# A change to a kernel

A Trainium2 kernel in Tile. Each change is traced through the code before it is run; then its result is given, and at the end why.

## The inputs

From the reference program:

~~~python
kernel_name = 'mk_flamingo_gated_d2_seqx_r2_5f9576'
~~~

The reference program's inputs, by name, type and shape:

~~~text
x: float32 [8, 100, 512]
ctx_1024: float32 [8, 722, 512]
mask_BxS2_ik0: int32 [8, 722]
g_xattn: float32 [2]
g_ffn: float32 [2]
L0_xattn_Wq: float32 [512, 512]
L0_xattn_bq: float32 [512]
L0_xattn_Wk: float32 [512, 512]
L0_xattn_bk: float32 [512]
L0_xattn_Wv: float32 [512, 512]
L0_xattn_bv: float32 [512]
L0_ffn_w1_w: float32 [2048, 512]
L0_ffn_w1_s: float32 [2048]
L0_ffn_w2_w: float32 [2048, 512]
L0_ffn_w2_s: float32 [2048]
L0_ffn_h1_w: float32 [2048, 2048]
L0_ffn_h1_s: float32 [2048]
L0_ffn_h2_w: float32 [2048, 2048]
L0_ffn_h2_s: float32 [2048]
L0_ffn_w3_w: float32 [512, 2048]
L0_ffn_w3_s: float32 [512]
L1_xattn_Wq: float32 [512, 512]
L1_xattn_bq: float32 [512]
L1_xattn_Wk: float32 [512, 512]
L1_xattn_bk: float32 [512]
L1_xattn_Wv: float32 [512, 512]
L1_xattn_bv: float32 [512]
L1_xattn_Wo: float32 [512, 512]
L1_xattn_bo: float32 [512]
L1_ffn_w_gate: float32 [2048, 512]
L1_ffn_w_up: float32 [2048, 512]
L1_ffn_w_down: float32 [512, 2048]
~~~

## The kernel

This version passes the check below. Parts that the changes do not touch are left out, as marked.

~~~python
import math
from contextlib import ExitStack
import concourse.bass as bass
import concourse.tile as tile
from concourse import mybir
from concourse._compat import with_exitstack
from concourse.masks import make_identity
F32 = mybir.dt.float32
F32R = mybir.dt.float32r
BF16 = mybir.dt.bfloat16
FP8 = mybir.dt.float8e4
I32 = mybir.dt.int32
U16 = mybir.dt.uint16
AF = mybir.ActivationFunctionType
ALU = mybir.AluOpType
AX = mybir.AxisListType
PSUM = bass.MemoryType.PSUM
ET = mybir.EngineType
ORDERED = {ET.PE, ET.DVE, ET.Activation, ET.Pool, ET.SP}
B, S, D = 8, 100, 512
SK = 722
H, W = 16, 32
T = B * S
P = 128
KC = D // P
HID = 2048
HC = HID // P
HALF = SK // 2
PARTS = [(0, 384), (384, SK - 384)]
KEYS = [(c * P, min(P, SK - c * P)) for c in range((SK + P - 1) // P)]
NK = len(KEYS)
TH, BH = T // 2, B // 2
EPS = 1e-5
MASK_C = 10000.0
MAGIC = 12582912.0
LOWEST = -3.0e38
MM = 1.0 / 600
def flow(tc: tile.TileContext, a: dict, out: bass.AP, verdict):
    nc = tc.nc
    short = verdict is not None
    top = ExitStack()
    top.enter_context(tc.manual_schedule(engines=ORDERED))
    def pool(es, name, bufs=1, side="left", **kw):
        name = name if short else name + "_all"
        return es.enter_context(
            tc.tile_pool(name=name, bufs=bufs, side=side, reuse_waits="tile", **kw)
        )
    const = pool(top, "const")
    small = pool(top, "small", 4)
    rows = pool(top, "rows", 2)
    kv_even = pool(top, "kv_even")
    wts = pool(top, "wts", 4)
    xts = pool(top, "xts")
    ps_sc = pool(top, "ps_sc", 4, space=PSUM)
    ps_p = pool(top, "ps_p", 2, space=PSUM)
    ps_t = pool(top, "ps_t", 2, space=PSUM)
    rooms = {}
    def load(name, shape, tag, home=const, src=None):
        t = home.tile(shape, F32, tag=tag, name=tag)
        nc.sync.dma_start(t, a[name] if src is None else src)
        return t
    def weights(src, shape, name):
        t = wts.tile(shape, F32, tag="w", name=name)
        nc.sync.dma_start(t, src)
        return t
    def four(tag, dtype=F32):
        return [xts.tile([P, TH], dtype, tag=f"{tag}{c}", name=f"{tag}{c}") for c in range(KC)]
    state = {"fill": iter(()), "owed": 0.0}
    def take(us):
        state["owed"] += us
        while state["owed"] > 0:
            spent = next(state["fill"], None)
            if spent is None:
                state["owed"] = 0.0
                return
            state["owed"] -= spent
    def refill(made):
        state["fill"] = made
        state["owed"] = 0.0
    mv = const.tile([S, B, 2], F32, tag="mv", name="mv")
    def ln_stats(b):
        st = small.tile([S, 6], F32, tag="st", name="st")
        nc.vector.bn_stats(st, x[:, b, :])
        nc.vector.bn_aggr(mv[:, b, :], st)
    def ln_rstd(b0, b1):
        n = b1 - b0
        v = small.tile([S, n], F32, tag="ln_v", name="ln_v")
        nc.vector.tensor_scalar_add(v, mv[:, b0:b1, 1], EPS)
        r = small.tile([S, n], F32, tag="ln_r", name="ln_r")
        nc.gpsimd.tensor_tensor(r, v, root[:, :n], ALU.pow)
        u = small.tile([S, n], F32, tag="ln_u", name="ln_u")
# ... lines 92 to 94 left out
        rstd = small.tile([S, n], F32, tag="ln_rstd", name="ln_rstd")
        nc.vector.tensor_mul(rstd, r, u)
        return rstd
    def ln_apply(dst, b, rstd):
        nc.vector.tensor_scalar(dst, x[:, b, :], mv[:, b, 0:1], rstd, ALU.subtract, ALU.mult)
    def ln_turned(h):
        rstd = ln_rstd(h * BH, (h + 1) * BH)
        def normal(i):
            xn = rows.tile([S, D], F32, tag="row", name="xn")
            ln_apply(xn, h * BH + i, rstd[:, i : i + 1])
            return xn
        xn = normal(0)
        yield None, None
        for i in range(BH):
            pt = ps_t.tile([P, KC, S], F32, tag="pst", name="ps_xn")
# ... lines 110 to 115 left out
    def load_ctx(i, part):
        k0, kn = PARTS[part]
        t = rooms["ctx"].tile([P, KC, PARTS[0][1]], F32, tag="ctxT", name=f"ctxT{i}_{part}")
        nc.sync.dma_start(t[:, :, :kn], a["ctxT"][i % B][:, :, k0 : k0 + kn])
        ctx_tiles[i, part] = t
    def projections(i, wk, wv, bk, more):
        home = rooms["kv_odd"] if i % 2 else kv_even
        kT = home.tile([P, KC, SK], F32, tag="kT", name=f"kT{i}")
        v = home.tile([P, NK, D], F32, tag="v", name=f"v{i}")
        if more:
            load_ctx(i + 1, 0)
        def make():
            for part, (k0, kn) in enumerate(PARTS):
                cT = ctx_tiles.pop((i, part))
                for oc in range(KC):
                    ps = ps_p.tile([P, 512], F32, tag="ps", name="ps_k")
                    for c in range(KC):
                        nc.tensor.matmul(
                            ps[:, :kn],
                            wk[:, c, oc * P : (oc + 1) * P],
                            cT[:, c, :kn],
                            start=(c == 0),
                            stop=(c == KC - 1),
                        )
                        if c == KC - 1:
                            nc.scalar.activation(
                                kT[:, oc, k0 : k0 + kn],
                                ps[:, :kn],
                                AF.Identity,
                                bias=bk[:, oc : oc + 1],
                            )
                        yield kn * MM
                for kc, (r0, rn) in enumerate(KEYS):
                    if not k0 <= r0 < k0 + kn:
                        continue
                    ps = ps_p.tile([P, 512], F32, tag="ps", name="ps_v")
                    for c in range(KC):
                        nc.tensor.matmul(
                            ps[:rn, :],
                            cT[:, c, r0 - k0 : r0 - k0 + rn],
                            wv[:, c, :],
                            start=(c == 0),
                            stop=(c == KC - 1),
                        )
                        if c == KC - 1:
                            nc.vector.tensor_copy(v[:rn, kc, :], ps[:rn, :])
                        yield D * MM
                if more and part == 0:
                    load_ctx(i + 1, 1)
        return kT, v, make()
    def queries(h, wq, bq, xT, dst):
        for cols, pt in ln_turned(h):
            if pt is not None:
                for c in range(KC):
                    nc.vector.tensor_copy(xT[c][:, cols], pt[:, c, :])
            yield
        for oc in range(KC):
            ps = ps_t.tile([P, 512], F32, tag="pst", name="ps_q")
            for c in range(KC):
                nc.tensor.matmul(
                    ps[:, :TH],
                    wq[:, c, oc * P : (oc + 1) * P],
                    xT[c],
                    start=(c == 0),
                    stop=(c == KC - 1),
                )
            nc.vector.tensor_scalar(
                dst[oc], ps[:, :TH], bq[:, oc : oc + 1], 1.0 / math.sqrt(W), ALU.add, ALU.mult
            )
            yield
    def turned_room():
        return [
            rooms["pT"].tile([P, TH], F32, tag="pT", name="xT", bufs=6) for _ in range(KC)
        ]
    def attention(layer, kv, follow, qT, bias_of, between, wo, bv, bo, pick):
        gate = tg[:S, layer : layer + 1]
        def scores(b, oc, h, kT, bias, ps, m2):
# ... lines 193 to 195 left out
            for j in range(4):
                rs = slice(j * W, (j + 1) * W)
                t = ps_sc.tile([P, 512], F32, tag="sc", name="sc")
# ... lines 199 to 217 left out
        def exponents(oc, ps, m2, sums):
            negm = small.tile([S, 4], F32, tag="negm", name="negm")
# ... lines 220 to 230 left out
        def turn(ps, c, vector):
            k0, kn = KEYS[c]
            bank = ps_t.tile([P, 512], F32, tag="pst", name="ps_pT")
            pt = bank[:, : 4 * S].rearrange("p (j s) -> p j s", j=4)
            for j in range(4):
                nc.tensor.transpose(pt[:kn, j, :], ps[j][:, k0 : k0 + kn], ident[:S, :S])
            sb = rooms["pT"].tile([P, 4, S], F32, tag="pT", name="pT", bufs=6)
            if vector and c % 2 == 0:
                nc.vector.tensor_copy(sb[:kn], pt[:kn])
            else:
                nc.scalar.copy(sb[:kn], pt[:kn])
            return sb, bank[:, 4 * S : 5 * S]
        def values(oc, v, pT, o, oT):
            for c, (k0, kn) in enumerate(KEYS):
                for j in range(4):
                    cols = slice((4 * oc + j) * W, (4 * oc + j + 1) * W)
                    nc.tensor.matmul(
                        o[j * W : (j + 1) * W, :],
                        v[:kn, c, cols],
                        pT[c][:kn, j, :],
                        start=(c == 0),
                        stop=(c == NK - 1),
                    )
            nc.vector.tensor_copy(oT[:, oc, :], o)
        def finish(b, oT, sums):
            rinv = small.tile([S, H], F32, tag="rinv", name="rinv")
            nc.vector.reciprocal(rinv, sums)
            yield
            if wo is None:
                pt = ps_t.tile([P, 512], F32, tag="pst", name="ps_ob")
# ... lines 261 to 263 left out
                t = rows.tile([S, D], F32, tag="row", name="t")
# ... lines 265 to 271 left out
            else:
                pr = ps_t.tile([P, 512], F32, tag="pst", name="ps_rT")
                nc.tensor.transpose(pr[:H, :S], rinv, ident[:S, :S])
                yield
                rT = small.tile([H, S], F32, tag="rT", name="rT")
                nc.vector.tensor_copy(rT, pr[:H, :S])
                yield
                pt = ps_t.tile([P, KC, S], F32, tag="pst", name="ps_r")
# ... lines 280 to 284 left out
                ps = ps_t.tile([P, 512], F32, tag="pst", name="ps_wo")
                for c in range(KC):
                    nc.tensor.matmul(
                        ps[:S, :], oT[:, c, :], wo[:, c, :], start=(c == 0), stop=(c == KC - 1)
                    )
                yield
                t = rows.tile([S, D], F32, tag="row", name="t")
                nc.vector.tensor_add(t, ps[:S, :], bo)
            yield
            nc.vector.scalar_tensor_tensor(x[:, b, :], t, gate, x[:, b, :], ALU.mult, ALU.add)
            ln_stats(b)
        held = None
        exps = ending = iter(())
        def settle():
            b0, oc0, v0, ps0, oT0, sums0 = held
            vector = layer == 0 or b0 < B - 1
            got = []
            for c in range(NK):
                got.append(turn(ps0, c, vector))
                take(0.74)
                if c in (0, 2, 4):
                    next(exps, None)
            values(oc0, v0, [g[0] for g in got], got[NK - 2][1], oT0)
            if oc0 < KC - 1:
                return iter(())
            end = finish(b0, oT0, sums0)
            next(end)
            return end
        nxt = kv
        for b in range(B):
            for _ in state["fill"]:
                pass
            kT, v = nxt[:2]
            nxt = follow(b)
            refill(nxt[2])
            bias = bias_of(b)
            sums = small.tile([S, H], F32, tag="sums", name="sums")
            oT = rooms["oT"].tile([P, KC, S], F32, tag="oT", name="oT")
            for oc in range(KC):
                ps = [rooms["p"].tile([S, SK], F32, tag="p", name="p") for _ in range(4)]
                m2 = small.tile([S, 4, 2], F32, tag="m2", name="m2")
                scores(b, oc, 0, kT, bias, ps, m2)
                for i in range(5):
                    next(exps, None)
                    take(0.66)
                    if i:
                        next(ending, None)
                for _ in exps:
                    pass
                scores(b, oc, 1, kT, bias, ps, m2)
                exps = exponents(oc, ps, m2, sums)
                for _ in range(3):
                    take(0.73)
                    next(ending, None)
                for _ in ending:
                    pass
                next(exps)
                between(b, oc)
                if held is not None:
                    ending = settle()
                held = (b, oc, v, ps, oT, sums)
        def last():
            for _ in exps:
                yield
            take(1.5)
            for _ in settle():
                yield
        return last()
    WT = F32R if short else F32
    COST = TH / 2400 * (1 if short else 4) + 0.016
    def block(src, shape, name):
        w = wts.tile(shape, WT, tag="w", name=name)
        nc.gpsimd.dma_start(w, src)
        return w
    def split(two, cols, src):
        if short:
            nc.scalar.copy(two[0][:, cols], src)
            nc.vector.tensor_sub(two[1][:, cols], src, two[0][:, cols].bitcast(F32))
        else:
            nc.scalar.copy(two[0][:, cols], src)
    HI_LO = (("xa", "xc"), ("xb", "xa")) if short else (("xa",), ("xb",))
    def normalised(h, tags):
        xs = list(zip(*[four(t, WT) for t in tags]))
        for cols, pt in ln_turned(h):
            if pt is not None:
                for c in range(KC):
                    split(xs[c], cols, pt[:, c, :])
            yield xs
    def product(acc, w, ins):
        for c, two in enumerate(ins):
            for k, part in enumerate(two):
                nc.tensor.matmul(
                    acc[:, :TH],
                    w[:, c, :],
                    part,
                    start=(c == 0 and k == 0),
                    stop=(c == len(ins) - 1 and k == len(two) - 1),
                )
                if (c, k) < (len(ins) - 1, len(two) - 1):
                    yield COST
    def feed_forward(hf, xs, sets, early_work, side_work, before_down, after_down):
        everything = slice(0, TH)
        def parts(home, oc):
            tags = ("hi", "lo") if short else ("hi",)
            return [
                home(oc).tile([P, TH], WT, tag=f"{t}{oc}", name=f"{t}{oc}") for t in tags
            ]
        h = []
        for op in range(HC // 2):
            w = block(a["w12"][op], [P, 2, 2, KC, P], "w12")
            for j in range(2):
                oc = 2 * op + j
                acc = []
                for m in range(2):
                    acc.append(ps_sc.tile([P, 512], F32, tag="sc", name="ps_h"))
                    yield from product(acc[m], w[:, m, j, :, :], xs)
                    if m == 0:
                        g = rows.tile([P, TH], F32, tag="g", name="g")
# ... lines 403 to 406 left out
                nc.vector.scalar_tensor_tensor(
                    g, acc[1][:, :TH], scales["w2_s"][:, oc : oc + 1], g, ALU.mult, ALU.mult
                )
                two = parts(sets[0], oc)
                split(two, everything, g)
                h.append(two)
                yield COST
        for layer, m in enumerate(("h1", "h2")):
            outs = []
            for oc in range(HC):
                w = block(a[m + "_w"][oc], [P, HC, P], m)
                acc = ps_sc.tile([P, 512], F32, tag="sc", name="ps_h")
                yield from product(acc, w, h)
                g = rows.tile([P, TH], F32, tag="g", name="g")
                nc.scalar.activation(
                    g, acc[:, :TH], AF.Gelu, scale=scales[m + "_s"][:, oc : oc + 1]
                )
                two = parts(sets[1 + layer], oc)
                split(two, everything, g)
                outs.append(two)
                next((early_work, side_work)[layer], None)
                yield COST
            h = outs
            for _ in (early_work, side_work)[layer]:
                pass
        before_down()
        yT = four("xc")
        for oc in range(KC):
            w = wts.tile([P, HC // KC, KC, P], WT, tag="w", name="w3")
            for q in range(HC // KC):
                nc.gpsimd.dma_start(w[:, q], a["w3_w"][q][:, :, oc * P : (oc + 1) * P])
            acc = ps_sc.tile([P, 512], F32, tag="sc", name="ps_w3")
            yield from product(acc, w.rearrange("p q c o -> p (q c) o"), h)
            nc.scalar.activation(yT[oc], acc[:, :TH], AF.Identity, scale=s3g[:, oc : oc + 1])
            yield COST
        after_down()
        for i in range(BH):
            pt = ps_t.tile([P, 512], F32, tag="pst", name="ps_y")
            for oc in range(KC):
                nc.tensor.transpose(
                    pt[:S, oc * P : (oc + 1) * P], yT[oc][:, i * S : (i + 1) * S], ident
                )
            yield 0.34
            b = hf * BH + i
            nc.vector.tensor_add(x[:, b, :], x[:, b, :], pt[:S, :])
            ln_stats(b)
    def inspections():
        blocks = [a["w12"][i].rearrange("p a b c d -> p (a b c d)") for i in range(HC // 2)]
        blocks += [a[m][i].rearrange("p a b -> p (a b)") for m in ("h1_w", "h2_w") for i in range(HC)]
        blocks += [a["w3_w"][i].rearrange("p a b -> p (a b)") for i in range(HC // KC)]
        n = HID // 2
        blocks = [src[:, h * n : (h + 1) * n] for src in blocks for h in range(2)]
        home = rooms["seen"]
        seen = home.tile([P, n], I32, tag="seen", name="seen")
        part = home.tile([P, n], I32, tag="part", name="part")
        nc.gpsimd.memset(seen, 0)
        def fetch(src):
            w = home.tile([P, n], F32, tag="w_seen", name="w_seen", bufs=2)
            nc.gpsimd.dma_start(w, src)
            return w
        w_next = fetch(blocks[0])
        for i in range(len(blocks)):
            w = w_next
            if i + 1 < len(blocks):
                w_next = fetch(blocks[i + 1])
            low = w.bitcast(U16).rearrange("p (n two) -> p n two", two=2)[:, :, 0]
            nc.gpsimd.tensor_copy(part, low)
            nc.gpsimd.tensor_tensor(seen, seen, part, ALU.add)
            yield
        worst = small.tile([P, 1], F32, tag="worst", name="worst")
        nc.vector.reduce_max(worst, seen, axis=AX.X)
        pt = ps_t.tile([P, 512], F32, tag="pst", name="ps_seen")
        nc.tensor.transpose(pt[:1, :P], worst, ident)
        most = small.tile([1, 1], F32, tag="most", name="most")
        nc.vector.reduce_max(most, pt[:1, :P], axis=AX.X)
        nc.vector.tensor_scalar_min(verdict, most, 1.0)
        yield
    quant = {}
    def mean_weights():
        for name in ("w_gate", "w_up", "w_down"):
            sums8 = small.tile([P, 8], F32, tag="w_sums", name="w_sums")
            for q in range(4):
                w = weights(a[name][q], [P, HID], name)
                yield
                for h in range(2):
                    cols = slice(h * HID // 2, (h + 1) * HID // 2)
                    i = 2 * q + h
                    nc.scalar.activation(
                        w[:, cols], w[:, cols], AF.Abs, accum_out=sums8[:, i : i + 1]
                    )
            yield
            row = small.tile([P, 1], F32, tag="w_row", name="w_row")
            nc.vector.reduce_sum(row, sums8, axis=AX.X)
            tot = ps_t.tile([P, 512], F32, tag="pst", name="ps_mean")
            nc.tensor.matmul(tot[:, 0:1], ones, row, start=True, stop=True)
            mean = const.tile([P, 1], F32, tag=name + "_m", name=name + "_m")
            nc.vector.tensor_scalar(mean, tot[:, 0:1], 1.0 / (D * HID), 1e-5, ALU.mult, ALU.max)
            inv = const.tile([P, 1], F32, tag=name + "_i", name=name + "_i")
            nc.vector.reciprocal(inv, mean)
            quant[name] = mean, inv
    def quantise_weights():
        for name in ("w_gate", "w_up", "w_down"):
            wq = rooms["q"].tile([P, 4, HID], FP8, tag=name, name=name + "_q")
            quant[name] += (wq,)
            for q in range(4):
                w = weights(a[name][q], [P, HID], name)
                yield
                nc.gpsimd.tensor_scalar(w, w, quant[name][1], MAGIC, ALU.mult, ALU.add)
                nc.gpsimd.tensor_scalar(w, w, MAGIC, -1.0, ALU.subtract, ALU.max)
                nc.gpsimd.tensor_scalar_min(w, w, 1.0)
                nc.gpsimd.tensor_copy(wq[:, q, :], w, saturate=False)
        mg, mu, md = (quant[name][0] for name in ("w_gate", "w_up", "w_down"))
        k = [const.tile([P, 1], F32, tag=f"q_k{i}", name=f"q_k{i}") for i in range(3)]
        nc.vector.tensor_scalar_mul(k[0], mg, 0.5 / 127.0)
        nc.vector.tensor_scalar(k[1], mu, k[0], 1.0 / 127.0, ALU.mult, ALU.mult)
        nc.vector.tensor_scalar(k[2], md, tg[:, 3:4], 1.0 / 127.0, ALU.mult, ALU.mult)
        quant["k"] = k
    factors = const.tile([S, B, 3], F32, tag="factors", name="factors")
    turned_rows = {}
    def quantised_tokens(b0, b1):
        for b in range(b0, b1):
            k = quant["k"]
            rstd = ln_rstd(b, b + 1)
            xn = rows.tile([S, D], F32, tag="row", name="xn4")
            ln_apply(xn, b, rstd)
            am = small.tile([S, 1], F32, tag="q_am", name="q_am")
            nc.vector.reduce_max(am, xn, axis=AX.X, apply_absolute_value=True)
            nc.vector.tensor_scalar_max(am, am, 1e-5)
            s = small.tile([S, 1], F32, tag="q_s", name="q_s")
            nc.vector.reciprocal(s, am)
            nc.vector.tensor_scalar_mul(s, s, 127.0)
            nc.vector.tensor_scalar(xn, xn, s, MAGIC, ALU.mult, ALU.add)
            xq = rows.tile([S, D], BF16, tag="g", name="xq")
            nc.vector.tensor_scalar(xq, xn, MAGIC, 127.0, ALU.subtract, ALU.min)
            f = factors[:, b, :]
            nc.vector.tensor_mul(f[:, 0:1], am, k[0][:S])
            nc.vector.tensor_scalar(f[:, 1:2], am, am, k[1][:S], ALU.mult, ALU.mult)
            nc.vector.tensor_scalar_mul(f[:, 2:3], f[:, 1:2], 127.0)
            yield
            pt = ps_t.tile([P, 8, S], BF16, tag="pst", name="ps_xq")
            for c in range(KC):
                nc.tensor.transpose(pt[:, c, :], xq[:, c * P : (c + 1) * P], ident_bf[:S, :S])
            if b // 2 not in turned_rows:
                turned_rows[b // 2] = xts.tile(
                    [P, 2, KC, S], BF16, tag=f"xb{b // 2}", name="xqT"
                )
            nc.scalar.copy(turned_rows[b // 2][:, b % 2], pt[:, :KC, :])
    def hidden_rows(b):
        xqT = turned_rows[b // 2][:, b % 2]
        h = wts.tile([S, HID], F32, tag="w", name="hid")
        m4 = small.tile([S, 4], F32, tag="q_m4", name="q_m4")
        for oc in range(HID // 512):
            cols = slice(oc * 512, (oc + 1) * 512)
            acc = []
            for name, home, tag in (("w_gate", ps_sc, "sc"), ("w_up", ps_p, "ps")):
                ps = home.tile([P, 512], F32, tag=tag, name="ps_gu")
                acc.append(ps)
                for c in range(KC):
                    nc.tensor.matmul(
                        ps[:S, :],
                        xqT[:, c, :],
                        quant[name][2][:, c, cols],
                        start=(c == 0),
                        stop=(c == KC - 1),
# ... lines 571 to 573 left out
                if len(acc) == 1:
                    g = rows.tile([S, 512], F32, tag="row", name="g4")
                    nc.scalar.activation(g, ps[:S, :], AF.Tanh, scale=factors[:, b, 0:1])
                    yield STEP
            nc.vector.scalar_tensor_tensor(g, g, 1.0, acc[0][:S, :], ALU.add, ALU.mult)
            nc.vector.tensor_mul(h[:, cols], g, acc[1][:S, :])
            nc.vector.reduce_max(
                m4[:, oc : oc + 1], h[:, cols], axis=AX.X, apply_absolute_value=True
            )
            yield STEP
        return h, m4
    STEP = D / 2400 + 0.002
    def quantised_hidden(b, h, m4, engine):
        am = small.tile([S, 1], F32, tag="q_am", name="q_am")
        nc.vector.reduce_max(am, m4, axis=AX.X)
        nc.vector.tensor_scalar(am, am, factors[:, b, 1:2], 1e-5, ALU.mult, ALU.max)
        s = small.tile([S, 1], F32, tag="q_s", name="q_s")
        nc.vector.reciprocal(s, am)
        nc.vector.tensor_mul(s, s, factors[:, b, 2:3])
        fd = small.tile([S, 1], F32, tag="fd", name="fd")
        nc.vector.tensor_mul(fd, am, quant["k"][2][:S])
        hq = rooms["q2"].tile([S, HID], BF16, tag="hq", name="hq", bufs=2)
        engine.tensor_scalar(h, h, s, MAGIC, ALU.mult, ALU.add)
        engine.tensor_scalar(hq, h, MAGIC, 127.0, ALU.subtract, ALU.min)
        return hq, fd
    def down_rows(b, hq, fd):
        hqT = rooms["q2"].tile([P, HC, S], BF16, tag="hqT", name="hqT", bufs=2)
        for q in range(2):
            pt = ps_t.tile([P, 8, S], BF16, tag="pst", name="ps_hq")
            for c in range(8):
                k = q * 8 + c
                nc.tensor.transpose(pt[:, c, :], hq[:, k * P : (k + 1) * P], ident_bf[:S, :S])
            nc.scalar.copy(hqT[:, q * 8 : (q + 1) * 8, :], pt)
            yield 0.5
        ps = ps_p.tile([P, 512], F32, tag="ps", name="ps_down")
        for c in range(HC):
            nc.tensor.matmul(
                ps[:S, :],
                hqT[:, c, :],
                quant["w_down"][2][:, c // KC, (c % KC) * D : (c % KC + 1) * D],
                start=(c == 0),
                stop=(c == HC - 1),
            )
            if c < HC - 1:
                yield STEP
        y = rows.tile([S, D], F32, tag="row", name="y4")
        nc.vector.scalar_tensor_tensor(y, ps[:S, :], fd, x[:, b, :], ALU.mult, ALU.add)
        nc.sync.dma_start(out[b], y)
        yield STEP
    def ffn_quantised():
        held = None
        for b in range(B - 1):
            h, m4 = yield from hidden_rows(b)
            now = quantised_hidden(b, h, m4, nc.gpsimd)
            if held is not None:
                yield from down_rows(b - 1, *held)
            held = now
        yield from down_rows(B - 2, *held)
    left, right = ExitStack(), ExitStack()
    if short:
        rooms["seen"] = pool(left, "seen")
    masks = pool(left, "masks", 2)
    rooms["ctx"] = pool(left, "ctx0", 3)
    rooms["kv_odd"] = pool(right, "kv_odd0", side="right")
    rooms["p"] = pool(right, "p0", 8, side="right")
    rooms["pT"] = pool(right, "pT0", side="right")
    rooms["oT"] = pool(right, "oT0", 2, side="right")
    wk = weights(a["L0_Wk"], [P, KC, D], "wk0")
    load_ctx(0, 0)
    wv = weights(a["L0_Wv"], [P, KC, D], "wv0")
    load_ctx(0, 1)
    x = const.tile([S, B, D], F32, tag="x", name="x")
    nc.sync.dma_start(x, a["x"])
    wq = weights(a["L0_Wq"], [P, KC, D], "wq0")
    bk = load("L0_bk", [P, KC], "bk0")
    bq = load("L0_bq", [P, KC], "bq0")
    bv = load(None, [S, D], "brow", const, a["L0_bv"].partition_broadcast(S))
    gates = const.tile([P, 4], F32, tag="gates", name="gates")
    nc.sync.dma_start(gates[:, 0:2], a["g_xattn"].partition_broadcast(P))
    nc.sync.dma_start(gates[:, 2:4], a["g_ffn"].partition_broadcast(P))
    ident = const.tile([P, P], F32, tag="ident", name="ident")
    make_identity(nc, ident)
    ident_bf = const.tile([P, P], BF16, tag="ident_bf", name="ident_bf")
    nc.vector.tensor_copy(ident_bf, ident)
    ones = const.tile([P, P], F32, tag="ones", name="ones")
    nc.vector.memset(ones, 1.0)
    zero = const.tile([S, 1], F32, tag="zero", name="zero")
    nc.vector.memset(zero, 0.0)
    root = const.tile([S, BH], F32, tag="root", name="root")
    nc.vector.memset(root, -0.5)
    tg = const.tile([P, 4], F32, tag="tg", name="tg")
# ... lines 665 to 667 left out
    def mask_bias(b):
        mf = masks.tile([S, SK], F32, tag="mask", name="mask")
        mi = mf.bitcast(I32)
        nc.sync.dma_start(mi, a["mask"][b : b + 1, :].partition_broadcast(S))
        nc.vector.tensor_copy(mf, mi)
        mm = small.tile([S, 1], F32, tag="mask_m", name="mask_m")
        nc.vector.reduce_max(mm, mf, axis=AX.X)
        nc.vector.tensor_scalar(mf, mf, mm, MASK_C, ALU.subtract, ALU.mult)
        return mf
    inspected = inspections() if short else iter(())
    biases = {}
    kv = projections(0, wk, wv, bk, True)
    refill(kv[2])
    take(9.0)
    qT = [four("xa"), four("xb")]
    for h in range(2):
        for _ in queries(h, wq, bq, turned_room(), qT[h]):
            take(1.6)
    biases[0] = mask_bias(0)
    wk1 = weights(a["L1_Wk"], [P, KC, D], "wk1")
    bk1 = load("L1_bk", [P, KC], "bk1")
    later = {}
    def follow0(b):
        if b + 1 < B:
            return projections(b + 1, wk, wv, bk, True)
        later["kv"] = projections(B, later["wk"], later["wv"], bk1, False)
        return later["kv"]
    entering = iter(())
    def between0(b, oc):
        nonlocal entering
        for _ in range(3):
            next(inspected, None)
        if oc == 1 and b + 1 < B:
            biases[b + 1] = mask_bias(b + 1)
        if b == 0 and oc == 1:
            later["wk"] = wk1
            later["wv"] = weights(a["L1_Wv"], [P, KC, D], "wv1")
        if (b, oc) == (B - 2, KC - 1):
            entering = normalised(0, HI_LO[0])
        if (b, oc) >= (B - 2, KC - 1):
            later["xs"] = next(entering)
    ending = attention(0, kv, follow0, qT, lambda b: biases[b], between0, None, bv, None, None)
    for _ in inspected:
        pass
    for _ in state["fill"]:
        pass
    left.close()
    scales = {k: load(k, [P, HC], k) for k in ("w1_s", "w2_s", "h1_s", "h2_s")}
    s3g = load(None, [P, KC], "s3", const, a["w3_s"].rearrange("o (c p) -> p (o c)", p=P))
    nc.vector.tensor_scalar_mul(s3g, s3g, tg[:, 2:3])
    homes = {(1, 0): pool(left, "hidden1a")}
    def home_1(oc):
        return homes[1, 2 * oc // HC]
    def home_2(oc):
        return homes[2, 0]
    def nothing():
        pass
    def second_tokens():
        for later["xs"] in normalised(1, HI_LO[1]):
            yield
    refill(
        feed_forward(
            0,
            later["xs"],
            (home_1, home_2, home_1),
            mean_weights(),
            second_tokens(),
            nothing,
            nothing,
        )
    )
    for _ in ending:
        take(1.1)
    right.close()
    homes[1, 1] = pool(left, "hidden1b")
    homes[2, 0] = pool(right, "hidden2", side="right")
    for _ in state["fill"]:
        pass
    second = {}
    def second_queries():
        wq = weights(a["L1_Wq"], [P, KC, D], "wq1")
        bq = load("L1_bq", [P, KC], "bq1")
        second["q"] = wq, bq
        second["qT"] = [four("xb")]
        yield from queries(0, wq, bq, four("xc"), second["qT"][0])
    def make_room():
        left.close()
        rooms["p"] = pool(left, "p1", 8)
        rooms["ctx"] = pool(ctx1, "ctx1", 3)
        for part in range(2):
            load_ctx(B + 1, part)
        second["wk"] = weights(a["L1_Wk"], [P, KC, D], "wk1")
        second["wv"] = weights(a["L1_Wv"], [P, KC, D], "wv1")
    def make_more_room():
        right.close()
        rooms["kv_odd"] = pool(right, "kv_odd1", side="right")
        rooms["pT"] = pool(right, "pT1", side="right")
        rooms["oT"] = pool(right, "oT1", 2, side="right")
        rooms["q"] = pool(right, "q", side="right")
    ctx1 = ExitStack()
    refill(
        feed_forward(
            1,
            later["xs"],
            (home_2, home_1, home_2),
            iter(()),
            second_queries(),
            make_room,
            make_more_room,
        )
    )
    for _ in state["fill"]:
        pass
    wo = weights(a["L1_Wo"], [P, KC, D], "wo1")
    bv = rows.tile([S, D], F32, tag="row", name="bv1")
    nc.sync.dma_start(bv, a["L1_bv"].partition_broadcast(S))
    bo = load(None, [S, D], "brow", const, a["L1_bo"].partition_broadcast(S))
    pick = []
    def output_bias():
        for g in range(2):
            t = xts.tile([H, 2, 4, W], F32, tag=f"xc{g}", name="pick")
            nc.vector.tensor_copy(
                t,
                ident[:H, g * 8 : (g + 1) * 8]
                .rearrange("p (c j) -> p c j", c=2)
                .unsqueeze(3)
                .to_broadcast([H, 2, 4, W]),
            )
            pick.append(t)
        pt = ps_t.tile([P, KC, S], F32, tag="pst", name="ps_bvT")
        for c in range(KC):
            nc.tensor.transpose(pt[:, c, :], bv[:, c * P : (c + 1) * P], ident[:S, :S])
        bvr = rooms["pT"].tile([P, KC, S], F32, tag="pT", name="bvr", bufs=6)
        nc.vector.tensor_copy(bvr, pt)
        take(0.7)
        ps = ps_t.tile([P, 512], F32, tag="pst", name="ps_bv")
        for c in range(KC):
            nc.tensor.matmul(
                ps[:S, :], bvr[:, c, :], wo[:, c, :], start=(c == 0), stop=(c == KC - 1)
            )
        nc.vector.tensor_add(bo, ps[:S, :], bo)
    def follow1(b):
        if b + 1 < B:
            return projections(B + b + 1, second["wk"], second["wv"], bk1, b + 2 < B)
        ctx1.close()
        rooms["q2"] = pool(left, "q2")
        return None, None, ffn_quantised()
    quantised = quantise_weights()
    def between1(b, oc):
        if (b, oc) == (0, 0):
            second["qT"].append(four("xa"))
            for _ in queries(1, *second["q"], turned_room(), second["qT"][1]):
                take(0.7)
            output_bias()
            return
        next(quantised, None)
        if (b, oc) in turning:
            next(turned, None)
    turning = {(4, 0), (4, 1), (4, 2), (4, 3), (5, 2), (6, 2), (7, 2), (7, 3)}
    turned = quantised_tokens(0, B - 1)
    ending = attention(
# ... lines 829 to 831 left out
        second["qT"],
        lambda b: zero.to_broadcast([S, SK]),
        between1,
        wo,
        None,
        bo,
        pick,
    )
    for _ in ending:
        take(1.1)
    for _ in quantised_tokens(B - 1, B):
# ... lines 843 to 845 left out
    while True:
        try:
            next(made)
            take(0.1)
        except StopIteration as end:
# ... lines 851 to 853 left out
    for _ in state["fill"]:
        pass
    for _ in down_rows(B - 1, hq, fd):
        pass
    for es in (left, right, top):
        es.close()
@with_exitstack
def flamingo_gated(ctx: ExitStack, tc: tile.TileContext, a: dict, out: bass.AP):
    nc = tc.nc
    keep = ctx.enter_context(tc.tile_pool(name="verdict", bufs=1))
    verdict = keep.tile([1, 1], I32, tag="verdict", name="verdict")
    flow(tc, a, out, verdict)
    general = nc.values_load(verdict[0:1, 0:1], min_val=0, max_val=1)
    with tc.If(general == 1):
        flow(tc, a, out, None)
def _layout(i):
    import numpy as np
    def square(w):
        return w.T.reshape(KC, P, D).transpose(1, 0, 2)
    def column(v):
        return v.reshape(-1, P).T
    def row(v):
        return v.reshape(1, -1)
    def paired(w):
        return w.reshape(HC // 2, 2, P, KC, P).transpose(0, 4, 1, 3, 2)
    def hidden(w):
        return w.reshape(HC, P, HC, P).transpose(0, 3, 2, 1)
    def back(w):
        return w.T.reshape(HC // KC, KC, P, D).transpose(0, 2, 1, 3)
    r = {
        "x": i["x"].transpose(1, 0, 2),
        "ctxT": i["ctx_1024"].transpose(0, 2, 1).reshape(B, KC, P, SK).transpose(0, 2, 1, 3),
        "mask": i["mask_BxS2_ik0"],
        "g_xattn": row(i["g_xattn"]),
        "g_ffn": row(i["g_ffn"]),
        "w12": np.stack([paired(i["L0_ffn_w1_w"]), paired(i["L0_ffn_w2_w"])], axis=2),
        "h1_w": hidden(i["L0_ffn_h1_w"]),
        "h2_w": hidden(i["L0_ffn_h2_w"]),
        "w3_w": back(i["L0_ffn_w3_w"]),
        "w3_s": row(i["L0_ffn_w3_s"]),
        "L1_Wo": square(i["L1_xattn_Wo"]),
# ... lines 895 to 901 left out
    for layer in ("L0", "L1"):
# ... lines 903 to 908 left out
def kernel(**inputs):
# ... lines 910 to 915 left out
    for name, v in laid.items():
        arrays[f"in_{name}"] = v
        args[name] = nc.dram_tensor(
            f"in_{name}", v.shape, mybir.dt.from_np(v.dtype), kind="ExternalInput"
        ).ap()
    out = nc.dram_tensor("out_0", (B, S, D), F32, kind="ExternalOutput").ap()
# ... lines 922 to 926 left out
~~~

## The check

Each version is built for the chip and then run in the instruction-level simulator with its race detector on. The run must end, and the outputs must be finite and agree with the reference within bounds. A version can fail by a data race, a semaphore race, a deadlock, NaN or inf, wrong values, a read of memory that it has not written, or a refusal by the build. The simulator fills memory that was never written with NaN and refuses most reads of bytes that still belong to an earlier tile. Tile gives a tile its slot at its first write; tiles of one tag take their slots in the order in which the code first writes them, while other ready work may be reordered; a deadlock over slots is found when the kernel is built. The race detector takes semaphore waits and drains, with what follows from them, as order. Queue order serves between TensorE's matmuls and transposes, except in the row-tile case below; on another engine it does not order a compute instruction's write after an earlier compute instruction's read, whatever the distance. It also counts as data races, when nothing orders them, two engines on one PSUM bank and 32-partition quadrant, reads included; two matmuls from different row tiles of one tiling mode into one bank and quadrant; and two Pool instructions in which different Q7 cores both read or both write the same 16 partitions, the cores being counted from each operand's start partition. A wait on an engine's compute instruction covers its earlier compute instructions. Most reads of SBUF or PSUM bytes last written under another tensor's name are refused, padding included.

## Change 1, to the kernel above

~~~diff
--- before.py
+++ after.py
@@ -351,11 +351,33 @@
                 yield
         return last()
     WT = F32R if short else F32
+    LOOKS = 4
     COST = TH / 2400 * (1 if short else 4) + 0.016
-    def block(src, shape, name):
-        w = wts.tile(shape, WT, tag="w", name=name)
-        nc.gpsimd.dma_start(w, src)
+    def block(loads, shape, name, seen):
+        raw = wts.tile(shape, F32, tag="w", name=name)
+        for dst, src in loads(raw):
+            nc.sync.dma_start(dst, src)
+        if not short:
+            return raw
+        w = wts.tile(shape, F32R, tag="w", name=name + "_r")
+        axes = " ".join("abcd"[: len(shape) - 1])
+        flat = f"p {axes} -> p ({axes})"
+        nc.gpsimd.tensor_copy(w.rearrange(flat), raw.rearrange(flat))
+        if seen is not None:
+            bits = raw.bitcast(I32).rearrange(flat)
+            n = HID // LOOKS
+            for i in range(LOOKS):
+                nc.vector.tensor_tensor(seen, seen, bits[:, i * n : (i + 1) * n], ALU.bitwise_or)
         return w
+    def judge(seen):
+        nc.vector.tensor_scalar(seen, seen, 0xFFF, None, ALU.bitwise_and)
+        worst = small.tile([P, 1], F32, tag="worst", name="worst")
+        nc.vector.reduce_max(worst, seen, axis=AX.X)
+        pt = ps_t.tile([P, 512], F32, tag="pst", name="ps_seen")
+        nc.tensor.transpose(pt[:1, :P], worst, ident)
+        most = small.tile([1, 1], F32, tag="most", name="most")
+        nc.vector.reduce_max(most, pt[:1, :P], axis=AX.X)
+        nc.vector.tensor_scalar_min(verdict, most, 1.0)
     def split(two, cols, src):
         if short:
             nc.scalar.copy(two[0][:, cols], src)
@@ -382,7 +404,11 @@
                 )
                 if (c, k) < (len(ins) - 1, len(two) - 1):
                     yield COST
-    def feed_forward(hf, xs, sets, early_work, side_work, before_down, after_down):
+    def feed_forward(hf, xs, sets, side_work, before_down, after_down):
+        seen = None
+        if short and hf == 0:
+            seen = sets[0](0).tile([P, HID // LOOKS], I32, tag="seen", name="seen")
+            nc.vector.memset(seen, 0)
         everything = slice(0, TH)
         def parts(home, oc):
             tags = ("hi", "lo") if short else ("hi",)
@@ -391,7 +417,7 @@
             ]
         h = []
         for op in range(HC // 2):
-            w = block(a["w12"][op], [P, 2, 2, KC, P], "w12")
+            w = block(lambda t: [(t, a["w12"][op])], [P, 2, 2, KC, P], "w12", seen)
             for j in range(2):
                 oc = 2 * op + j
                 acc = []
@@ -414,7 +440,7 @@
         for layer, m in enumerate(("h1", "h2")):
             outs = []
             for oc in range(HC):
-                w = block(a[m + "_w"][oc], [P, HC, P], m)
+                w = block(lambda t: [(t, a[m + "_w"][oc])], [P, HC, P], m, seen)
                 acc = ps_sc.tile([P, 512], F32, tag="sc", name="ps_h")
                 yield from product(acc, w, h)
                 g = rows.tile([P, TH], F32, tag="g", name="g")
@@ -424,22 +450,29 @@
                 two = parts(sets[1 + layer], oc)
                 split(two, everything, g)
                 outs.append(two)
-                next((early_work, side_work)[layer], None)
+                if layer == 1:
+                    next(side_work, None)
                 yield COST
             h = outs
-            for _ in (early_work, side_work)[layer]:
-                pass
+        for _ in side_work:
+            pass
         before_down()
         yT = four("xc")
         for oc in range(KC):
-            w = wts.tile([P, HC // KC, KC, P], WT, tag="w", name="w3")
-            for q in range(HC // KC):
-                nc.gpsimd.dma_start(w[:, q], a["w3_w"][q][:, :, oc * P : (oc + 1) * P])
+            cols = slice(oc * P, (oc + 1) * P)
+            w = block(
+                lambda t: [(t[:, q], a["w3_w"][q][:, :, cols]) for q in range(HC // KC)],
+                [P, HC // KC, KC, P],
+                "w3",
+                seen,
+            )
             acc = ps_sc.tile([P, 512], F32, tag="sc", name="ps_w3")
             yield from product(acc, w.rearrange("p q c o -> p (q c) o"), h)
             nc.scalar.activation(yT[oc], acc[:, :TH], AF.Identity, scale=s3g[:, oc : oc + 1])
             yield COST
         after_down()
+        if seen is not None:
+            judge(seen)
         for i in range(BH):
             pt = ps_t.tile([P, 512], F32, tag="pst", name="ps_y")
             for oc in range(KC):
@@ -450,77 +483,64 @@
             b = hf * BH + i
             nc.vector.tensor_add(x[:, b, :], x[:, b, :], pt[:S, :])
             ln_stats(b)
-    def inspections():
-        blocks = [a["w12"][i].rearrange("p a b c d -> p (a b c d)") for i in range(HC // 2)]
-        blocks += [a[m][i].rearrange("p a b -> p (a b)") for m in ("h1_w", "h2_w") for i in range(HC)]
-        blocks += [a["w3_w"][i].rearrange("p a b -> p (a b)") for i in range(HC // KC)]
-        n = HID // 2
-        blocks = [src[:, h * n : (h + 1) * n] for src in blocks for h in range(2)]
-        home = rooms["seen"]
-        seen = home.tile([P, n], I32, tag="seen", name="seen")
-        part = home.tile([P, n], I32, tag="part", name="part")
-        nc.gpsimd.memset(seen, 0)
-        def fetch(src):
-            w = home.tile([P, n], F32, tag="w_seen", name="w_seen", bufs=2)
-            nc.gpsimd.dma_start(w, src)
-            return w
-        w_next = fetch(blocks[0])
-        for i in range(len(blocks)):
-            w = w_next
-            if i + 1 < len(blocks):
-                w_next = fetch(blocks[i + 1])
-            low = w.bitcast(U16).rearrange("p (n two) -> p n two", two=2)[:, :, 0]
-            nc.gpsimd.tensor_copy(part, low)
-            nc.gpsimd.tensor_tensor(seen, seen, part, ALU.add)
-            yield
-        worst = small.tile([P, 1], F32, tag="worst", name="worst")
-        nc.vector.reduce_max(worst, seen, axis=AX.X)
-        pt = ps_t.tile([P, 512], F32, tag="pst", name="ps_seen")
-        nc.tensor.transpose(pt[:1, :P], worst, ident)
-        most = small.tile([1, 1], F32, tag="most", name="most")
-        nc.vector.reduce_max(most, pt[:1, :P], axis=AX.X)
-        nc.vector.tensor_scalar_min(verdict, most, 1.0)
-        yield
     quant = {}
-    def mean_weights():
-        for name in ("w_gate", "w_up", "w_down"):
-            sums8 = small.tile([P, 8], F32, tag="w_sums", name="w_sums")
-            for q in range(4):
-                w = weights(a[name][q], [P, HID], name)
-                yield
-                for h in range(2):
-                    cols = slice(h * HID // 2, (h + 1) * HID // 2)
-                    i = 2 * q + h
-                    nc.scalar.activation(
-                        w[:, cols], w[:, cols], AF.Abs, accum_out=sums8[:, i : i + 1]
-                    )
-            yield
+    STAGE = 342
+    def stages(name):
+        where = [(q, c0, min(STAGE, HID - c0)) for q in range(4) for c0 in range(0, HID, STAGE)]
+        def fetch(i):
+            q, c0, n = where[i]
+            t = xts.tile([P, STAGE], F32, tag=f"xc{i % 2}", name="w_stage")
+            nc.sync.dma_start(t[:, :n], a[name][q][:, c0 : c0 + n])
+            return t[:, :n], i, q, slice(c0, c0 + n)
+        coming = fetch(0)
+        for i in range(len(where)):
+            now = coming
+            if i + 1 < len(where):
+                coming = fetch(i + 1)
+            yield now
+    NAMES = ("w_gate", "w_up", "w_down")
+    dram = top.enter_context(
+        tc.tile_pool(name="dram" if short else "dram_all", bufs=1, space=bass.MemoryType.DRAM)
+    )
+    def quantise_weights():
+        for name in NAMES:
+            n = 4 * -(-HID // STAGE)
+            sums = small.tile([P, n], F32, tag="w_sums", name="w_sums")
+            for w, i, q, cols in stages(name):
+                nc.scalar.activation(w, w, AF.Abs, accum_out=sums[:, i : i + 1])
+                yield
             row = small.tile([P, 1], F32, tag="w_row", name="w_row")
-            nc.vector.reduce_sum(row, sums8, axis=AX.X)
+            nc.vector.reduce_sum(row, sums, axis=AX.X)
             tot = ps_t.tile([P, 512], F32, tag="pst", name="ps_mean")
             nc.tensor.matmul(tot[:, 0:1], ones, row, start=True, stop=True)
             mean = const.tile([P, 1], F32, tag=name + "_m", name=name + "_m")
             nc.vector.tensor_scalar(mean, tot[:, 0:1], 1.0 / (D * HID), 1e-5, ALU.mult, ALU.max)
             inv = const.tile([P, 1], F32, tag=name + "_i", name=name + "_i")
             nc.vector.reciprocal(inv, mean)
-            quant[name] = mean, inv
-    def quantise_weights():
-        for name in ("w_gate", "w_up", "w_down"):
-            wq = rooms["q"].tile([P, 4, HID], FP8, tag=name, name=name + "_q")
-            quant[name] += (wq,)
-            for q in range(4):
-                w = weights(a[name][q], [P, HID], name)
-                yield
-                nc.gpsimd.tensor_scalar(w, w, quant[name][1], MAGIC, ALU.mult, ALU.add)
-                nc.gpsimd.tensor_scalar(w, w, MAGIC, -1.0, ALU.subtract, ALU.max)
-                nc.gpsimd.tensor_scalar_min(w, w, 1.0)
-                nc.gpsimd.tensor_copy(wq[:, q, :], w, saturate=False)
-        mg, mu, md = (quant[name][0] for name in ("w_gate", "w_up", "w_down"))
+            wq = dram.tile([P, 4, HID], FP8, tag=name, name=name + "_dram")
+            quant[name] = mean, inv, wq
+        mg, mu, md = (quant[name][0] for name in NAMES)
         k = [const.tile([P, 1], F32, tag=f"q_k{i}", name=f"q_k{i}") for i in range(3)]
         nc.vector.tensor_scalar_mul(k[0], mg, 0.5 / 127.0)
         nc.vector.tensor_scalar(k[1], mu, k[0], 1.0 / 127.0, ALU.mult, ALU.mult)
         nc.vector.tensor_scalar(k[2], md, tg[:, 3:4], 1.0 / 127.0, ALU.mult, ALU.mult)
         quant["k"] = k
+        for name in NAMES:
+            _, inv, wq = quant[name]
+            for w, i, q, cols in stages(name):
+                nc.gpsimd.tensor_scalar(w, w, inv, MAGIC, ALU.mult, ALU.add)
+                nc.gpsimd.tensor_scalar(w, w, MAGIC, -1.0, ALU.subtract, ALU.max)
+                nc.gpsimd.tensor_scalar_min(w, w, 1.0)
+                t = xts.tile([P, STAGE], FP8, tag=f"xc{2 + i % 2}", name="wq_stage")
+                t = t[:, : cols.stop - cols.start]
+                nc.gpsimd.tensor_copy(t, w, saturate=False)
+                nc.sync.dma_start(wq[:, q, cols], t)
+                yield
+    def fetch_quantised():
+        for name in NAMES:
+            t = rooms["q"].tile([P, 4, HID], FP8, tag=name, name=name + "_q")
+            nc.sync.dma_start(t, quant[name][2])
+            quant[name] = quant[name][:2] + (t,)
     factors = const.tile([S, B, 3], F32, tag="factors", name="factors")
     turned_rows = {}
     def quantised_tokens(b0, b1):
@@ -630,8 +650,6 @@
             held = now
         yield from down_rows(B - 2, *held)
     left, right = ExitStack(), ExitStack()
-    if short:
-        rooms["seen"] = pool(left, "seen")
     masks = pool(left, "masks", 2)
     rooms["ctx"] = pool(left, "ctx0", 3)
     rooms["kv_odd"] = pool(right, "kv_odd0", side="right")
@@ -674,7 +692,7 @@
         nc.vector.reduce_max(mm, mf, axis=AX.X)
         nc.vector.tensor_scalar(mf, mf, mm, MASK_C, ALU.subtract, ALU.mult)
         return mf
-    inspected = inspections() if short else iter(())
+    quantised = quantise_weights()
     biases = {}
     kv = projections(0, wk, wv, bk, True)
     refill(kv[2])
@@ -695,20 +713,20 @@
     entering = iter(())
     def between0(b, oc):
         nonlocal entering
-        for _ in range(3):
-            next(inspected, None)
+        for _ in range(6):
+            next(quantised, None)
         if oc == 1 and b + 1 < B:
             biases[b + 1] = mask_bias(b + 1)
         if b == 0 and oc == 1:
             later["wk"] = wk1
             later["wv"] = weights(a["L1_Wv"], [P, KC, D], "wv1")
         if (b, oc) == (B - 2, KC - 1):
+            for _ in quantised:
+                pass
             entering = normalised(0, HI_LO[0])
         if (b, oc) >= (B - 2, KC - 1):
             later["xs"] = next(entering)
     ending = attention(0, kv, follow0, qT, lambda b: biases[b], between0, None, bv, None, None)
-    for _ in inspected:
-        pass
     for _ in state["fill"]:
         pass
     left.close()
@@ -730,7 +748,6 @@
             0,
             later["xs"],
             (home_1, home_2, home_1),
-            mean_weights(),
             second_tokens(),
             nothing,
             nothing,
@@ -770,7 +787,6 @@
             1,
             later["xs"],
             (home_2, home_1, home_2),
-            iter(()),
             second_queries(),
             make_room,
             make_more_room,
@@ -812,15 +828,14 @@
         ctx1.close()
         rooms["q2"] = pool(left, "q2")
         return None, None, ffn_quantised()
-    quantised = quantise_weights()
     def between1(b, oc):
         if (b, oc) == (0, 0):
             second["qT"].append(four("xa"))
             for _ in queries(1, *second["q"], turned_room(), second["qT"][1]):
                 take(0.7)
             output_bias()
+            fetch_quantised()
             return
-        next(quantised, None)
         if (b, oc) in turning:
             next(turned, None)
     turning = {(4, 0), (4, 1), (4, 2), (4, 3), (5, 2), (6, 2), (7, 2), (7, 3)}
~~~

### Trace

1. Hunks in order.
- `block` takes `loads` and `seen`. In the short flow it writes two tiles of wts tag "w": `raw` (sync DMA) and `name + "_r"` (Pool copy to F32R). DVE ORs the raw bits into `seen`.
- `judge`: masks `seen`, then reduce, transpose in a "pst" bank, and `verdict`.
- `feed_forward`: loses `early_work`, adds `seen` [P, 512] I32 in `sets[0](0)`, and its w12, h1, h2 and w3 loads go through `block`.
- `inspections`, `mean_weights` and pool "seen" go.
- `stages`/`quantise_weights`: stage F32 in xts tags xc0/xc1 and FP8 in xc2/xc3, write a DRAM tile, and run in `between0`.
- `fetch_quantised`: DRAM to `rooms["q"]`, called at (0, 0) of `between1`.

2. Does the staging finish before `normalised(0, ("xa","xc"))` claims the xc tags? HID 2048 over STAGE 342 gives 6 pieces (five of 342, one of 338). That is 24 per name, 72 for means and 72 for quantising: 144 yields. `between0` advances 6 per call; 144 is reached at call 24, and (B-2, KC-1) is call 28. There `for _ in quantised: pass` also drains it before `entering` is made. That closes the ordering.

3. Staging slots, each of one buffer. Trip 0: `fetch(0)` in xc0, `fetch(1)` in xc1, then Abs on xc0. Trip 1: `fetch(2)` writes xc0 after that Abs was written in the code. Middle trip 12: `fetch(13)` takes xc1, whose piece 11 was consumed on trip 11. Last trip 23 fetches nothing; the next name's `fetch(0)` reuses xc0 after piece 22. Every claim follows the last accessor of the tile it replaces. The FP8 tiles alternate xc2/xc3 and are released by their stores to DRAM. `quant[name]` holds mean, inv and the DRAM tile before the second loop; the DRAM read in `fetch_quantised` is of the same tile, which Tile tracks.

4. Are all sums columns written? `sums` has `4 * -(-2048 // 342)` = 24 columns and i runs 0..23. Yes.

5. Operand legality. `raw` to F32R is a Pool copy SBUF to SBUF. The bitwise OR and AND run on DVE over I32, and the Trainium skill's page on DVE scalar operands and raw-bit mode says such ops are exact on the 32-bit lane. `seen` is zeroed by `nc.vector.memset(seen, 0)` before the first OR. `judge` comes after the fourth w3 block in half 0, when all 4 × 512 columns of each block have been ORed. `verdict` is written once, in the short flow, where `short and hf == 0`.

6. Space, since `seen` now lives beside hidden1a, hidden1b and hidden2. Bytes per partition, tiles padded to 32:
- const: about 20704 from the printed tags (x 16384, brow 2048, ident and ones 1024, ident_bf 256, the rest small).
- small: 1120 × 4 = 4480, with w_sums at 96.
- rows 4096 + 3200 = 7296; kv_even 11552 + 12288 = 23840; wts 4 × 8192 = 32768; xts 12 × 1600 = 19200.
- hidden sets: 2 × 32 × 1600 = 102400. verdict 32.
Sum 210720; with `seen` 2048 it is 212768, against about 208 KiB. The printed tags leave next to nothing. The left-out lines (in `exponents`, `scores`, `ln_rstd`) could hold further small tags, so this total cannot be settled; it is tight, not a shown overflow.

7. Slots of wts tag "w" (4 buffers), since each short block now needs two at once. Half 0: wk1 and wv1 were last read by layer-1 projection 0, whose generator is drained by `for _ in state["fill"]: pass` before `feed_forward(0, ...)` is refilled. `mean_weights` no longer takes slots. For op 0: raw, w_r; op 1: raw, w_r; op 2 takes slots whose copy, ORs and matmuls were already written. No trouble. w3 in half 0: `before_down` is `nothing`, so all four slots are available.

8. Half 1, layers w12 and h1: same as above. In h2, `second_queries` runs as side work and does `wq = weights(a["L1_Wq"], ...)`, kept in `second["q"] = wq, bq`. Its last reader is `queries(1, *second["q"], ...)` in `between1` at (0, 0), after the whole of `feed_forward(1, ...)`. So slot 1 is held from h2 on. Three slots remain for raw and w_r: enough.

9. Half 1, w3. `before_down()` is `make_room`, which runs `second["wk"] = weights(...)` and `second["wv"] = weights(...)`. Both DMAs are written before the w3 blocks, and SP keeps code order under `manual_schedule`. Their readers are `projections(B + b + 1, second["wk"], second["wv"], ...)` in `follow1`, in attention 1. So wq1, wk1 and wv1 hold three of four slots throughout w3.

10. What does w3 oc = 0 then need? `raw` is first written by `nc.sync.dma_start(dst, src)` and takes the fourth slot. `w` is first written by `nc.gpsimd.tensor_copy(w..., raw...)` and needs a fifth. Could `raw` be freed first? No: its only reader here (`seen` is None in half 1) is that same copy. Could wq1 be freed? Its last reader is a PE matmul written after the w3 matmuls, which read `w`; PE keeps code order. wk1 and wv1 are likewise read only by later PE work. Each possible release stands behind the copy that waits for it: a cycle. Before the change w3 used one tile and took exactly the fourth slot, so that held.

11. Could the earlier h2 blocks matter? Their raw and w_r tiles are released by work already written, so they only supply the slots counted above. The general flow returns `raw` alone and keeps four; the cycle is in the short flow, which is always built.

12. Remaining places. In `fetch_quantised`, `rooms["q"]` is made in `make_more_room`, before `between1`; the names are set before `hidden_rows` reads `quant[name][2]`. The lambdas over `op`, `oc` and `cols` are called at once inside `block`, so late binding does not bite.

13. Weighing. The five-tiles-for-four-slots cycle in half 1's w3 follows from printed lines on every schedule, and a slot deadlock is found when the kernel is built. The space total is the only rival, resting on unseen tags with next to nothing left. Forecast: the build should stop with a deadlock over the "w" slots.

Verdict before the run: it deadlocks (chance of passing: 4 in 100).

### Result

The version deadlocked.

~~~text
DeadlockException: Deadlock detected!
Tile w3_r_9725 (needed by I-9726, InstTensorCopy from kernel.py::365) is waiting for a slot of tag 'w' of pool 'wts' (bufs=4); all of that tag's slots are held by w3_9720, wk1_9712, wq1_8965, wv1_9714.
If the tiles on a line above must be live at the same time, raise bufs= for their tag or give some of them another tag.
  line 937, in kernel: with tile.TileContext(nc) as tc:
~~~

## Trying a fix

Steps 9 and 10 already name this fault. The message's holders are w3_9720 as raw, wk1_9712, wq1_8965 and wv1_9714; w3_r_9725, first written by the copy I-9726, is the fifth live tile for bufs=4. The two early key and value loads are the ones that can move.

~~~diff
--- before.py
+++ after.py
@@ -774,6 +774,4 @@
         for part in range(2):
             load_ctx(B + 1, part)
-        second["wk"] = weights(a["L1_Wk"], [P, KC, D], "wk1")
-        second["wv"] = weights(a["L1_Wv"], [P, KC, D], "wv1")
     def make_more_room():
         right.close()
@@ -782,4 +780,6 @@
         rooms["oT"] = pool(right, "oT1", 2, side="right")
         rooms["q"] = pool(right, "q", side="right")
+        second["wk"] = weights(a["L1_Wk"], [P, KC, D], "wk1")
+        second["wv"] = weights(a["L1_Wv"], [P, KC, D], "wv1")
     ctx1 = ExitStack()
     refill(
~~~

During w3 only wq1 stays held, so three slots serve raw and w_r. After the last w3 product, wk1 and wv1 take slots whose readers are already written, and wo1 takes the fourth. Their first reader comes in follow1, later still. No tile or byte is added. The remaining risk is a fault the deadlock hid: the DRAM round trip, or the bitwise verdict. Chance of passing: 77 in 100.

The patched version passed the check.

The run confirms that three slots suffice for w3 beside wq1, and that the space, the DRAM round trip and the verdict pass; it was not run on a chip. The patch cures the fault for the check. It places the wk1 and wv1 loads after all the w3 blocks in the code, so they can no longer be issued before the w3 loads. `block` is another place to mend: where `seen` is None, one tile would do.

## Why change 1 failed

The deciding rule is Tile's: a tile takes its slot at its first write, and the slot must have been released by the last use of the tile before it. The build showed it. Before the change, each w3 block was one tile, filled by four DMAs, so no second tile's first write waited for a slot behind the first. `manual_schedule(engines=ORDERED)` lets no later TensorE reader run ahead to free a slot.

On a chip. The build stops while the instructions are being ordered, so no program exists and nothing reaches a chip.

The trace in hindsight. The forecast was right. Step 10 decided it, and steps 8 and 9 supplied the holders.

Step 6 left its space total open because of left-out lines, at 212768 bytes of about 208 KiB from the printed tags. The patched version keeps the same `seen` tile and passes, so its run settles that the space suffices.

To carry over. When a change makes a helper open two tiles of a shared tag instead of one, count the slots at each call site, including long-lived tiles that side work and callbacks such as `before_down` have already opened there.
